# A change to a kernel

A Trainium2 kernel in raw Bass. Each change is traced through the code before it is run; then its result is given, and at the end why.

## The inputs

From the reference program:

~~~python
kernel_name = 'mk_seq_postln_d2_jaxref_r8_1ad02a'
~~~

The reference program's inputs, by name, type and shape:

~~~text
L0_attn_x: float32 [4, 512, 256]
L0_attn_Wq: float32 [256, 256]
L0_attn_Wk: float32 [256, 256]
L0_attn_Wv: float32 [256, 256]
L0_attn_Wo: float32 [256, 256]
L0_attn_Wb: float32 [256, 16]
L0_ffn_amp_w: float32 [256, 256]
L0_ffn_amp_b: float32 [256]
L0_ffn_ph_w: float32 [256, 256]
L0_ffn_ph_b: float32 [256]
L0_ffn_ent_w: float32 [2, 256, 1024]
L0_ffn_ent_b: float32 [2, 1024]
L0_ffn_ent_pw: float32 [2, 1024, 256]
L0_ffn_ent_pb: float32 [2, 256]
L0_ffn_path_w: float32 [2, 2, 256, 256]
L0_ffn_path_b: float32 [2, 2, 256]
L0_ffn_phase: float32 [2, 2, 256]
L0_ffn_ln3_g: float32 [2, 256]
L0_ffn_ln3_b: float32 [2, 256]
L0_ffn_ln4_g: float32 [2, 256]
L0_ffn_ln4_b: float32 [2, 256]
L1_attn_c_attn_w: float32 [288, 256]
L1_attn_c_attn_b: float32 [288]
L1_attn_c_proj_w: float32 [256, 256]
L1_attn_c_proj_b: float32 [256]
L1_ffn_Wg: float32 [256, 8]
L1_ffn_W: float32 [8, 256, 256]
L1_ffn_b: float32 [8, 256]
~~~

## The kernel

This version passes the check below. Parts that the changes do not touch are left out, as marked.

~~~python
from contextlib import ExitStack
import numpy as np
import concourse.bass as bass
from concourse import mybir
ALU = mybir.AluOpType
ACT = mybir.ActivationFunctionType
AX = mybir.AxisListType
F32 = mybir.dt.float32
BF16 = mybir.dt.bfloat16
P = 128
B, N, D, H = 4, 512, 256, 16
HD = D // H
KD = D // P
R = 32
NT = N // R
G4 = 4
NG = NT // G4
HG = H // 4
CH = 16
# ... lines 20 to 22 left out
NGRP = B * HG
E = 8
PI = float(np.pi)
# ... lines 26 to 30 left out
    def sem(name):
        held.append(nc.alloc_semaphore(prefix + name))
        return held[-1]
    return sem
def bcast(ap, dims):
    return bass.AP(tensor=ap.tensor, offset=ap.offset, ap=[list(ap.ap[0])] + [list(d) for d in dims])
# ... lines 37 to 41 left out
def phase_qkv(nc, g):
    with ExitStack() as ctx:
        sb = lambda n, s, d=F32: ctx.enter_context(nc.sbuf_tensor(n, s, d))
        sem = semaphores(nc, ctx, "")
        WC = 3 * D + H
# ... lines 47 to 51 left out
        qp = sb("q_slot_rows", [P, G4, H, 32])
        QKT = [g.rows32k[:, 8 * 2 * D:].rearrange("p (x b i) -> p x b i", x=8, b=B), sb("q_kb_T", [P, 8, B, P])]
        cosT, sinT = sb("rope_cos", [P, NT, HD]), sb("rope_sin", [P, NT, HD])
        ss = sb("k_sumsq", [P, G4, H])
# ... lines 56 to 62 left out
        ps = g.ps
# ... lines 64 to 66 left out
        def store_heads(eng, q, x, r0, n):
            eng.dma_start(g.heads_d[x, r0:r0 + n].rearrange("p (x b n) -> p (x b) n", x=HG, b=B)[:, :, q * P:(q + 1) * P],
                          QKT[q % 2][r0:r0 + n, 4 * x:4 * x + 4, :, :].rearrange("p x b n -> p (x b) n")).then_inc((g.q_st, g.k_st)[x][q % 2], 16)
        @block.sync
        def _(sp):
            def load_x(q):
                for b in range(B):
                    sp.dma_start(g.X[R * b:R * b + R, G4 * q:G4 * q + G4, :], x_d[b, P * q:P * q + P].rearrange("(c i) d -> i c d", i=R)).then_inc(ld_x[q], 16)
            sp.dma_start(g.idf[:, :], g.ident_d).then_inc(ld_i, 16)
# ... lines 76 to 91 left out
        def _(act):
# ... lines 93 to 105 left out
            def k_operands(c):
                q, o = c // G4, c % G4 * R
                act.wait_ge(kT_ps, c + 1)
                nc.scalar.copy(g.KT[:, :, c, :], ps[:, 6, :].rearrange("p (g m) -> p g m", g=HG)).then_inc(kk_sb, 1)
                if q >= 2 and c % G4 == 0:
                    act.wait_ge(g.k_st[q % 2], 16 * 4 * (q // 2))
                nc.scalar.copy(QKT[q % 2][:, 4:8, :, o:o + R], ps[:, 6, :].rearrange("p (x b i) -> p x b i", x=4, b=B)).then_inc(kk_sb, 1)
# ... lines 113 to 120 left out
            def k_rows(q):
                act.wait_ge(kn_ok, q + 1)
                nc.scalar.copy(g.VK[:, q * G4:(q + 1) * G4, :, HD:2 * HD], g.KBP[:, q * G4:(q + 1) * G4, :, 0:HD]).then_inc(kr_ok, 1)
# ... lines 124 to 141 left out
        def rope_views(q):
            rs = slice(q % 2 * G4, q % 2 * G4 + G4)
            return qk[:, rs, :].rearrange("p c (h e) -> p c h e", e=HD), t2[:, :, :].rearrange("p c (h e) -> p c h e", e=HD)
        def sines(engine, q, h):
            qv, t2v = rope_views(q)
            for lo, hi in ((0, 8), (8, 0)):
                sv = bcast(sinT[:, q * G4:(q + 1) * G4, lo:lo + 8], [[HD, G4], [0, H], [1, 8]])
                engine.tensor_tensor(t2v[:, :, h:h + H, lo:lo + 8], qv[:, :, h:h + H, hi:hi + 8], sv, ALU.mult).then_inc(sin_ok, 1)
        def key_rows(eng, engine, q):
            gs = slice(q * G4, (q + 1) * G4)
# ... lines 152 to 154 left out
            engine.tensor_tensor(g.KBP[:, gs, :, 0:HD], kv, bcast(ss[:, :, :], [[H, G4], [1, H], [0, HD]]), ALU.mult).then_inc(kn_ok, 1)
            eng.wait_ge(kn_ok, q + 1)
            eng.wait_ge(beta_ok, 2 * q + 2)
            engine.tensor_tensor(g.KBP[:, gs, :, HD:2 * HD], g.KBP[:, gs, :, 0:HD], bcast(g.beta[:, gs, :], [[H, G4], [1, H], [0, HD]]), ALU.mult).then_inc(kb_ok, 1)
        @block.vector
        def _(dve):
# ... lines 161 to 163 left out
            def evac(c):
                dve.wait_ge(v_ps, c + 1)
                nc.vector.tensor_copy(g.VK[:, c, :, 0:HD], ps[:, 4 + c % 2, 0:D].rearrange("p (h e) -> p h e", h=H))
                nc.vector.tensor_copy(g.beta[:, c, :], ps[:, 4 + c % 2, D:D + H]).then_inc(v_sb, 1)
            def q_operands(c):
                q, o = c // G4, c % G4 * R
# ... lines 170 to 172 left out
                nc.vector.tensor_copy(QKT[q % 2][:, 0:4, :, o:o + R], ps[:, 7, :].rearrange("p (x b i) -> p x b i", x=4, b=B)).then_inc(qt_sb, 1)
            def cosines_and_sums(q):
# ... lines 175 to 179 left out
                cv = bcast(cosT[:, q * G4:(q + 1) * G4, :], [[HD, G4], [0, 2 * H], [1, HD]])
                nc.vector.tensor_tensor(t1[:, :, :].rearrange("p c (h e) -> p c h e", e=HD), rope_views(q)[0], cv, ALU.mult).then_inc(cos_ok, 1)
# ... lines 182 to 185 left out
                if q == LAST:
                    dve.wait_ge(ss_ok, q + 1)
                    sines(nc.vector, q, H)
            def beta_steps(q):
                be = g.beta[:, q * G4:(q + 1) * G4, :]
                dve.wait_ge(bexp, q + 1)
                nc.vector.tensor_scalar(be, be, 0.5, 0.5, ALU.mult, ALU.add).then_inc(beta_ok, 1)
                dve.wait_ge(beta_ok, 2 * q + 1)
                nc.vector.reciprocal(be, be).then_inc(beta_ok, 1)
            def keys(q):
                rs = slice(q % 2 * G4, q % 2 * G4 + G4)
# ... lines 197 to 226 left out
        def _(pool):
            pool.wait_ge(ld_c, 32)
            for q in range(NG):
                rs = slice(q % 2 * G4, q % 2 * G4 + G4)
# ... lines 231 to 233 left out
                nc.gpsimd.tensor_tensor(t2[:, :, D:], qk[:, rs, D:], qk[:, rs, D:], ALU.mult).then_inc(sq_ok, 1)
                sines(nc.gpsimd, q, 0)
                if q < LAST:
                    pool.wait_ge(ss_ok, q + 1)
                    sines(nc.gpsimd, q, H)
                    key_rows(pool, nc.gpsimd, q)
        @block.tensor
        def _(pe):
            pe.wait_ge(ld_i, 16)
            def xpose(c):
# ... lines 244 to 247 left out
                for k in range(KD):
                    last = nc.tensor.transpose(ps[:, c % 2, k * P:(k + 1) * P], g.X[:, c, k * P:(k + 1) * P], g.idf[:, :])
                last.then_inc(xT_ps, 1)
            def project(c):
# ... lines 252 to 260 left out
                for k in range(KD):
                    last = nc.tensor.matmul(ps[:, 4 + c % 2, 0:D + H], xT[:, c % G4, k, :], w[:, k, 2 * D:], start=(k == 0), stop=(k == KD - 1))
                last.then_inc(v_ps, 1)
            def q_heads(c):
# ... lines 265 to 267 left out
                for x in range(HG):
                    last = nc.tensor.transpose(ps[:, 7, x * P:(x + 1) * P], qp[:, c % G4, 4 * x:4 * x + 4, :].rearrange("p h e -> p (h e)"), g.idf[:, :])
                last.then_inc(qT_ps, 1)
            def k_heads(c):
# ... lines 272 to 274 left out
                for x in range(HG):
                    last = nc.tensor.transpose(ps[:, 6, x * P:(x + 1) * P], g.KBP[:, c, 4 * x:4 * x + 4, :].rearrange("p h e -> p (h e)"), g.idf[:, :])
                last.then_inc(kT_ps, 1)
            xpose(0)
            for c in range(NT + KLAG):
                if c + 1 < NT:
                    xpose(c + 1)
                if c < NT:
                    project(c)
                if QLAG <= c < NT + QLAG:
                    q_heads(c - QLAG)
                if KLAG <= c:
                    k_heads(c - KLAG)
# ... lines 288 to 302 stand in the diff
        H2 = H // 2
        AT = g.rows32k[:, :].rearrange("p (x f c n) -> p x f c n", x=2, f=2, c=NT)
        L = sb("block_A", [P, 2, CH, H2, CH])
        T = sb("block_inv", [P, 2, CH, H2, CH])
        tmp = sb("update", [P, 64 * H2])
        bl = sb("block_beta", [P, CH, H])
        NP, NT4, STEPS = NT // 2, NT // 4, 2 * (CH - 1)
        TD = [t.rearrange("p (c x h i) -> p c x h i", c=4, x=2 * B, h=H2) for t in (g.rows32k[:, 0:4 * P * H2], g.rows32k[:, 4 * P * H2:8 * P * H2],
                                                                                   L[:, :, :, :, :].rearrange("p x j h i -> p (x j h i)"))]
# ... lines 312 to 316 left out
        ld, start_ok = sem("chain_consts_loaded"), sem("chain_start")
        td_zero, td_ld, uw_ps = sem("inv_diagonals_zeroed"), [sem(f"inv_diagonal_loaded{i}") for i in range(3)], sem("uw_psum")
        block = ctx.enter_context(nc.Block())
        def diagonal(copy, u, b):
            r, x, c = slice(R * b, R * b + R), u // NP, u % NP * 2
            src = ps[r, 4 * (u % 2):4 * (u % 2) + 4, :].rearrange("p j (y m) -> p j y m", y=4)[:, :, :, R * b:R * b + R].rearrange("p j y (f m) -> p f y j m", f=2)
            return copy(AT[r, x, :, c:c + 2, :].rearrange("p f c (q j m) -> p f (c q) j m", q=2, j=4), src)
        def uw_rows(copy, u):
            x, c = u // NP, u % NP * 2
            return copy(UW[:, 2 * x:2 * x + 2, c:c + 2, :], ps[:, u % 4, :].rearrange("p (c q m) -> p q c m", c=2, q=2))
        def load_blocks(eng, x, hf):
            for i in range(2):
                eng.wait_ge(gram_st[2 * x + i], 16)
            for b in range(B):
                p0 = 2 * NT * b + hf
                src = bass.AP(tensor=g.gram_d.tensor, offset=((x * P + R * b + CH * hf) * 2 + hf) * NT * P, ap=[[P, NT], [2 * NT * P, CH], [1, P]])
                eng.dma_start(L[p0:p0 + 2 * NT - 1:2, x, :, :, :].rearrange("p j h i -> p j (h i)"), src).then_inc(l_ok[x], 16)
        def load_inverse(eng, n, hf):
# ... lines 335 to 339 left out
            for b in range(B):
                r0, p0 = R * b + CH * hf, 2 * NT * b + 8 * t + hf
                src = bass.AP(tensor=g.inv_d.tensor, offset=(x * P + p0) * CH * P, ap=[[P, CH], [2 * CH * P, 4], [1, P]])
                eng.dma_start(TD[BUF[n]][r0:r0 + CH, :, 2 * b + hf, :, :].rearrange("p c h i -> p c (h i)"), src).then_inc(td_ld[BUF[n]], 16)
# ... lines 344 to 351 left out
        def _(pe):
# ... lines 353 to 365 left out
            for u in range(2 * NP):
# ... lines 367 to 371 left out
                for cc in range(2):
                    for q in range(2):
                        for j in range(4):
                            last = nc.tensor.matmul(ps[SLOT * j:SLOT * j + SLOT, u % 4, (2 * cc + q) * P:(2 * cc + q + 1) * P],
                                                    g.VK[:, u % NP * 2 + cc, 4 * (2 * x + q) + j, :], TD[BUF[n]][:, u % 2 * 2 + cc, :, 4 * q + j, :], start=True, stop=True)
                last.then_inc(uw_ps, 1)
        @block.vector
        def _(dve):
# ... lines 380 to 386 left out
            for x in range(2):
                dve.wait_ge(l_ok[x], 16 * 2 * B)
                for j in range(0, CH, 4):
                    lj = L[:, x, j:j + 4, :, j + 1:]
                    nc.vector.tensor_tensor(lj, lj, bcast(bl[:, j:j + 4, H2 * x:H2 * x + H2], [[H, 4], [1, H2], [0, CH - 1 - j]]), ALU.mult).then_inc(la_ok, 1)
                if x == 0:
                    dve.wait_ge(t_init, CH + 1)
                for j in range(CH - 1):
                    n_m, n_i = j + 1, CH - 1 - j
                    t = bcast(tmp[:, :], [[H2 * n_i, n_m], [n_i, H2], [1, n_i]])
                    a = bcast(L[:, x, j, :, j + 1:], [[0, n_m], [CH, H2], [1, n_i]])
                    tj = bcast(T[:, x, 0:1, :, j:j + 1], [[H2 * CH, n_m], [CH, H2], [0, n_i]])
                    ti = T[:, x, 0:n_m, :, j + 1:]
                    if j == 0:
                        dve.wait_ge(la_ok, CH // 4 * (x + 1))
                    if j or x:
                        dve.wait_ge(t_step, STEPS * x + 2 * j)
                    nc.vector.tensor_tensor(t, a, tj, ALU.mult).then_inc(t_step, 1)
# ... lines 405 to 429 left out
                uw_rows(nc.scalar.copy, u).then_inc(uw_ok[1], 1)
                if u == NP + 1:
                    load_inverse(act, 7, 1)
        @block.gpsimd
        def _(pool):
            for i in range(2):
                heads_stored(pool, g, i)
            nc.gpsimd.memset(T[:, :, :, :, :], 0.0).then_inc(t_init, 1)
# ... lines 438 to 452 stand in the diff
        def _(sp):
            for i in range(2):
                heads_stored(sp, g, i)
            sp.wait_ge(g.beta_st, 16)
            for b in range(B):
                for hf in range(2):
                    src = bass.AP(tensor=g.beta_d.tensor, offset=(R * b + CH * hf) * NT * H, ap=[[H, NT], [NT * H, CH], [1, H]])
                    p0 = 2 * NT * b + hf
                    sp.dma_start(bl[p0:p0 + 2 * NT - 1:2, :, :], src).then_inc(bl_ok, 16)
            for y in range(4):
                x, o = y // 2, y % 2 * NT // 2
                for i in range(2):
                    sp.wait_ge(at_ok[i], 8 * (y + 1))
                sp.dma_start(g.gram_d[x, :, :, o * P:(o + NT // 2) * P], AT[:, x, :, o:o + NT // 2, :].rearrange("p f c n -> p f (c n)")).then_inc(gram_st[y], 16)
                if y == 1:
                    load_blocks(sp, 0, 0)
                    load_blocks(sp, 0, 1)
            load_blocks(sp, 1, 0)
            sp.dma_start(eye[:, :], g.chain_d[:, 0:2 * HD]).then_inc(ld, 16)
            sp.dma_start(minus[:, :], g.chain_d[:, 2 * HD:2 * HD + 2]).then_inc(ld, 16)
            sp.dma_start(half[:, :], g.chain_d[:, 2 * HD + 2:2 * HD + 4]).then_inc(ld, 16)
            for x in range(2):
                sp.wait_ge(t_step, STEPS * (x + 1))
                sp.dma_start(g.inv_d[x], T[:, x, :, :, :].rearrange("p m h i -> p (m h i)")).then_inc(inv_st, 16)
# ... lines 477 to 494 stand in the diff
                    if s:
                        pe.wait_ge(is_ok[f], 2 * s)
# ... lines 497 to 504 stand in the diff
                        pe.wait_ge(vn_ok[f], s + 1)
# ... lines 506 to 526 stand in the diff
            for s in range(NB2):
# ... lines 528 to 536 stand in the diff
            act.wait_ge(ones_ok, 1)
# ... lines 538 to 565 stand in the diff
ROWS = [[(3, 0)], [(1, 0)], [(1, 0)], [(3, 0)], [(2, 0), (0, 384)], [(2, 0), (0, 384)]]
UNITS = 6
PTW = 1280
PV_AT = {1: [(0, 0)], 2: [(1, 512)], 3: [(2, 1024)], 4: [(3, 896)]}
def row_units(G, k):
    n = (G + 1, k + 3) if k < 3 else (G + 2, k - 3)
    return [n] if 0 <= n[0] < NGRP else []
ROW_ORDER = []
for _G in range(-2, NGRP):
# ... lines 575 to 579 left out
def load_heads(eng, g, b):
    eng.dma_start(g.QS[:, b % g.NS, :, :], g.heads_d[0].rearrange("p (x b n) -> p x b n", x=HG, b=B)[:, :, b, :]).then_inc(g.heads_ld[b], 16)
    for j in range(4):
        load_keys(eng, g, b, j)
def load_keys(eng, g, b, j):
    r = slice(SLOT * j + HD, SLOT * j + 2 * HD)
    eng.dma_start(g.KS[r, b % g.NS, :, :], g.heads_d[1, r].rearrange("p (x b n) -> p x b n", x=HG, b=B)[:, :, b, :]).then_inc(g.heads_ld[b], 16)
def phase_attention(nc, g, name, OT, QT, KT, streamed, max_row, va):
    with ExitStack() as ctx:
        sb = lambda n, s, d=F32: ctx.enter_context(nc.sbuf_tensor(f"{name}_{n}", s, d))
        sem = semaphores(nc, ctx, f"{name}_")
        ps = g.ps
        PT = sb("probs", [P, 2, 4, PTW])
        QM = sb("q_and_max", [P, 2, N])
        mx = sb("neg_max_rows", [P, 2, 4, P])
        junk = sb("masked_scores", [P, 2, 2, N], BF16)
        zero_ok, row_ps, row_ok = sem("max_rows_zeroed"), sem("score_rows_psum"), sem("row_unit_done")
# ... lines 597 to 604 left out
        def _(sp):
            if streamed:
                for b in range(g.NS, B):
                    sp.wait_ge(e_ps, 2 * UNITS * HG * (b - g.NS + 1))
# ... lines 609 to 612 left out
        def _(pe):
            def scoresT(G, u, i, part):
                b, gq, j = G // HG, G % HG, 2 * (u % 2) + i
# ... lines 616 to 623 left out
                w = N - kb * P
                r = slice(SLOT * j, SLOT * j + SLOT)
                mm = nc.tensor.matmul(ps[:, e_bank(G, u, i), o:o + w], KT(b, gq)[r, kb * P:(kb + 1) * P], QM[r, G % 2, kb * P:N], start=True, stop=True)
                if part == len(KEYS[u // 2]) - 1:
                    mm.then_inc(e_ps, 1)
            def rows(G, u, i, part):
                b, gq, j = G // HG, G % HG, 2 * (u % 2) + i
                if part == 0 and i == 0:
                    if ROW_AT[G, u] >= 2:
                        pe.wait_ge(row_ok, ROW_AT[G, u] - 1)
                    if streamed and u == 0 and gq == 0:
                        pe.wait_ge(g.heads_ld[b], 16 * (5 if b else 6))
                t, o = ROWS[u][part]
                w = (t + 1) * P
                r = slice(SLOT * j, SLOT * j + SLOT)
# ... lines 639 to 641 left out
            def maxT(G):
                pe.wait_ge(row_ok, max(ROW_AT[G, UNITS] - 1, ROW_AT[G, UNITS - 1] + 1))
                for t in range(4):
                    last = nc.tensor.transpose(ps[:, row_bank(G, UNITS, 0), t * P:(t + 1) * P], mx[:, G % 2, t, :], g.idf[:, :])
                last.then_inc(row_ps, 1)
            def pv(G, kb, o):
                b, gq = G // HG, G % HG
# ... lines 649 to 652 left out
                w = N - kb * P
                for j in range(4):
                    last = nc.tensor.matmul(ps[SLOT * j:SLOT * j + SLOT, PV_BANK, kb * P:N], va(b, kb, 4 * gq + j), PT[:, G % 2, j, o:o + w], start=(kb == 0), stop=(kb == 3))
                if kb == 3:
                    last.then_inc(pv_ok, 1)
            pe.wait_ge(zero_ok, 1)
# ... lines 659 to 675 left out
        def _(dve):
            nc.vector.memset(mx[:, :, :, :], 0.0).then_inc(zero_ok, 1)
            dve.wait_ge(zero_ok, 1)
            for n, (G, u) in enumerate(ROW_ORDER):
                b, gq = G // HG, G % HG
                dve.wait_ge(row_ps, n + 1)
                if u < UNITS:
                    h0 = 2 * (u % 2)
                    for t, o in ROWS[u]:
                        w = (t + 1) * P
                        for i in range(2):
                            out = mx[:, G % 2, t, SLOT * (h0 + i) + max_row:SLOT * (h0 + i) + max_row + 1]
                            last = nc.vector.tensor_tensor_reduce(out=junk[:, ROW_AT[G, u] % 2, i, o:o + w], in0=ps[:, row_bank(G, u, i), o:o + w], in1=g.maskq[:, N - w:N], scale=-1.0,
# ... lines 689 to 695 left out
        def _(act):
            def out_group(G):
                b, gq = G // HG, G % HG
                act.wait_ge(pv_ok, G + 1)
                nc.scalar.copy(OT[:, gq, :, R * b:R * b + R], ps[:, PV_BANK, :].rearrange("p (c i) -> p c i", c=NT)).then_inc(ot_sb, 1)
# ... lines 701 to 721 left out
class LayerNorm:
    def __init__(self, nc, ctx, name, eps):
        self.nc = nc
        sb = lambda n, s: ctx.enter_context(nc.sbuf_tensor(f"{name}_{n}", s, F32))
        sem = semaphores(nc, ctx, f"{name}_")
        self.eps = eps
        self.st, self.mv, self.sd, self.rs = sb("stats", [P, 4, 6]), sb("mean_var", [P, 4, 2]), sb("std", [P, 4, 1]), sb("rstd", [P, 4, 1])
        self.nm, self.nm_ok = sb("neg_mean_rstd", [P, 4, 1]), sem("neg_mean_rstd_ok")
        self.st_ok, self.mv_ok, self.sd_ok, self.rs_ok, self.y_ok = sem("stats_ok"), sem("mean_var_ok"), sem("std_ok"), sem("rstd_ok"), sem("normalized")
    def stats(self, dve, n, x):
# ... lines 732 to 734 left out
        nc.vector.bn_stats(self.st[:, s, :], x).then_inc(self.st_ok, 1)
    def mean_var(self, dve, n):
        dve.wait_ge(self.st_ok, n + 1)
        self.nc.vector.bn_aggr(self.mv[:, n % 4, :], self.st[:, n % 4, :]).then_inc(self.mv_ok, 1)
# ... lines 739 to 746 left out
    def shift(self, dve, n):
        s = n % 4
        dve.wait_ge(self.rs_ok, n + 1)
        self.nc.vector.scalar_tensor_tensor(out=self.nm[:, s, :], in0=self.mv[:, s, 0:1], scalar=-1.0, in1=self.rs[:, s, :],
                                            op0=ALU.mult, op1=ALU.mult).then_inc(self.nm_ok, 1)
# ... lines 752 to 755 left out
    def apply(self, dve, n, out, x):
        s = n % 4
        dve.wait_ge(self.rs_ok, n + 1)
        self.nc.vector.tensor_scalar(out, x, self.mv[:, s, 0:1], self.rs[:, s, :], ALU.subtract, ALU.mult).then_inc(self.y_ok, 1)
def phase_out_proj(nc, g, OT):
    with ExitStack() as ctx:
        sb = lambda n, s, d=F32: ctx.enter_context(nc.sbuf_tensor(f"l1p_{n}", s, d))
        sem = semaphores(nc, ctx, "l1p_")
        ps = g.ps
        W, bias = g.cpT, g.cpb
        rec, on, onT = sb("inv_sum", [P, 2, H]), sb("heads", [P, 2, D]), sb("headsT", [P, 2, KD, P])
# ... lines 767 to 780 left out
        def _(pe):
            def rows(c):
                if c >= 2:
                    pe.wait_ge(on_ok, c - 1)
                for q in range(HG):
                    last = nc.tensor.transpose(ps[:, c % 2, q * P:(q + 1) * P], OT[:, q, c, :], g.idf[:, :])
                last.then_inc(o_ps, 1)
            def headsT(c):
# ... lines 789 to 791 left out
                for k in range(KD):
                    last = nc.tensor.transpose(ps[:, 2 + c % 2, k * P:(k + 1) * P], on[:, c % 2, k * P:(k + 1) * P], g.idf[:, :])
# ... lines 794 to 801 left out
            def xpose(c):
# ... lines 803 to 805 left out
                for k in range(KD):
                    last = nc.tensor.transpose(ps[:, 6, k * P:(k + 1) * P], g.X[:, c, k * P:(k + 1) * P], g.idf[:, :])
# ... lines 808 to 830 left out
        def _(dve):
            def heads(c):
# ... lines 833 to 835 left out
                v = ps[:, c % 2, :].rearrange("p (h e) -> p h e", h=H)
                nc.vector.reciprocal(rec[:, c % 2, :], v[:, :, HD]).then_inc(rec_ok, 1)
                dve.wait_ge(rec_ok, c + 1)
                nc.vector.tensor_tensor(on[:, c % 2, :].rearrange("p (h e) -> p h e", h=H), v[:, :, 0:HD],
                                        bcast(rec[:, c % 2, :], [[1, H], [0, HD]]), ALU.mult).then_inc(on_ok, 1)
# ... lines 841 to 903 left out
def phase_proj_weights(nc, g, OT):
    KF = 4 * D // P
    with ExitStack() as ctx:
        sb = lambda n, s, d=F32: ctx.enter_context(nc.sbuf_tensor(f"l0p_{n}", s, d))
        sem = semaphores(nc, ctx, "l0p_")
        ps = g.ps
# ... lines 910 to 942 left out
        def _(pe):
# ... lines 944 to 973 left out
            def columns():
                pe.wait_ge(g.early_ld, 16 * EARLY_LOADS)
                nc.tensor.transpose(bank("cols")[:, 0:NVEC], g.vec_rows[0:NVEC, :], g.idf[0:NVEC, 0:NVEC]).then_inc(w_ps, 1)
# ... lines 977 to 988 left out
            def ent_product(l, m):
# ... lines 990 to 994 left out
                nc.tensor.matmul(o[:, m * P:(m + 1) * P], g.idf[:, :], g.idf[:, :], start=False, stop=True).then_inc(w_ps, 1)
# ... lines 996 to 1122 left out
        def _(dve):
            def heads(c):
# ... lines 1125 to 1130 left out
                nc.vector.tensor_tensor(on[:, c % 2, :].rearrange("p (h e) -> p h e", h=H), hv[:, :, 0:HD], bcast(rec[:, c % 2, :], [[1, H], [0, HD]]), ALU.mult).then_inc(on_ok, 1)
# ... lines 1132 to 1177 left out
            def path_weights(l):
                o = ready(f"mod{l}")
                dve.wait_ge(g.path_ld, 16 * 4)
                nc.vector.tensor_tensor(pw[:, l, 0, :, :], pw[:, l, 0, :, :], bcast(o[:, 0:D], [[0, KD], [1, D]]), ALU.mult).then_inc(path_st, 1)
                nc.vector.tensor_tensor(pw[:, l, 1, :, :], pw[:, l, 1, :, :], bcast(o[:, D:], [[0, KD], [1, D]]), ALU.mult).then_inc(free(f"mod{l}"), 1)
# ... lines 1183 to 1186 left out
                for k in range(KD):
                    wd = Wf[:, 2 * l + 1, k, k * P:(k + 1) * P]
                    nc.vector.tensor_tensor(wd, wd, g.idf[:, :], ALU.add).then_inc(path_st, 1)
            def fold(s):
# ... lines 1191 to 1196 left out
                nc.vector.tensor_scalar(wm[:, s, :], wm[:, s, :], 1.0 / D, None, ALU.mult).then_inc(mean_st, 1)
# ... lines 1198 to 1228 left out
            def inner_products():
# ... lines 1230 to 1232 left out
                nc.vector.tensor_tensor(g.KQ[:, :], o[:, 6 * KD:6 * KD + NQUAD], fac[:, :], ALU.mult).then_inc(quad_st, 1)
# ... lines 1234 to 1346 left out
        def _(pool):
# ... lines 1348 to 1350 left out
            nc.gpsimd.tensor_tensor(cen[:, 0, :], cen[:, 0, :], g.idf[:, :], ALU.add).then_inc(const_ok, 1)
# ... lines 1352 to 1369 left out
def phase_ffn(nc, g):
    with ExitStack() as ctx:
        sb = lambda n, s, d=F32: ctx.enter_context(nc.sbuf_tensor(f"ffn_{n}", s, d))
        sem = semaphores(nc, ctx, f"ffn_")
        ps = g.ps
# ... lines 1375 to 1380 left out
        S, sT = sb("deviations", [P, NT, SLOT]), sb("deviationsT", [P, 2, P])
# ... lines 1382 to 1486 left out
        def _(act):
            def l1_weights(j):
# ... lines 1489 to 1496 left out
                elif j == 2:
                    nc.scalar.copy(g.wq[:, :, HG, :, 0:HD], bass.AP(tensor=src.tensor, offset=src.offset, ap=[list(src.ap[0]), [P, KD], [0, 4], [1, HD]]))
                    nc.scalar.copy(g.wq[:, :, HG, 0:2, V_ROW:V_ROW + HD // 2], src[:, :, HD:2 * HD].rearrange("p k (s e) -> p k s e", s=2)).then_inc(t_sb, 1)
                else:
                    nc.scalar.copy(g.cpT[:, :, (j - 3) * P:(j - 2) * P], src).then_inc(t_sb, 1)
            def l1_x(c):
                n = L1T + 5 + c
                act.wait_ge(t_ps, n + 1)
                nc.scalar.copy(g.xT1[:, :, :, c * R:(c + 1) * R], ps[:, n % 2, 0:KD * P].rearrange("p (k b i) -> p k b i", k=KD, b=B)).then_inc(t_sb, 1)
# ... lines 1506 to 1593 left out
        def _(dve):
# ... lines 1595 to 1601 left out
            def angle(q):
                gs = slice(q * G4, (q + 1) * G4)
                dve.wait_ge(sg_ok, 2 * q + 1)
                nc.vector.tensor_scalar(U[:, gs, :], Z[:, gs, D:], -1.0, 0.5, ALU.mult, ALU.add).then_inc(ar_ok, 1)
                dve.wait_ge(ar_ok, 2 * q + 1)
                nc.vector.tensor_tensor(Z[:, gs, D:], Z[:, gs, D:], U[:, gs, :], ALU.max).then_inc(ar_ok, 1)
            def amplitude(q):
# ... lines 1609 to 1611 left out
                nc.vector.tensor_tensor(U[:, gs, :], Z[:, gs, D:], Z[:, gs, 0:D], ALU.mult).then_inc(h0_ok, 1)
# ... lines 1613 to 1615 left out
            def variance(q, s):
# ... lines 1617 to 1645 left out
                if s == 4:
                    dve.wait_ge(sr_ok, 3 * q + 3)
                    step(nc.vector.scalar_tensor_tensor(out=e4[:, gs], in0=s3, scalar=EPS_LN, in1=s3, op0=ALU.mult, op1=ALU.mult))
            def last_rows(c):
# ... lines 1650 to 1652 left out
                nc.vector.scalar_tensor_tensor(out=U[:, c, :], in0=ps[:, y_bank(c), 0:D], scalar=rs[:, c:c + 1], in1=g.gb_last[:, 0, :], op0=ALU.mult, op1=ALU.mult).then_inc(hz_ok, 1)
# ... lines 1654 to 1698 left out
def load_l1_qkv(sp, g):
# ... lines 1700 to 1708 left out
    for j in range(4):
        for x in range(HG + 1):
            o = HD * (4 * x + j) if x < HG else D
            sp.dma_start(g.qk_bias[SLOT * j:SLOT * j + HD, x:x + 1], bass.AP(tensor=cb.tensor, offset=o, ap=[[1, HD], [1, 1]])).then_inc(g.l1_ld, 16)
    for s in range(2):
        r = SLOT * s + V_ROW
        sp.dma_start(g.qk_bias[r:r + HD // 2, HG:HG + 1], bass.AP(tensor=cb.tensor, offset=D + HD + HD // 2 * s, ap=[[1, HD // 2], [1, 1]])).then_inc(g.l1_ld, 16)
    sp.dma_start(g.cpb[:, :], rows_bcast(d["L1_attn_c_proj_b"], 0, D)).then_inc(g.l1_ld, 16)
L1_LOADS = 5 + 4 * (HG + 1) + 3
def phase_l1_qkv(nc, g):
    with ExitStack() as ctx:
        sem = semaphores(nc, ctx, f"l1q_")
        ps = g.ps
        q_ps, q_sb, v_ps, v_ok, one = sem("qT_psum"), sem("qT_sbuf"), sem("v_psum"), sem("v_ok"), sem("ones")
        block = ctx.enter_context(nc.Block())
        UNIT = [(b, x) for b in range(B) for x in (HG, 0, 1, 2, 3)]
        @block.tensor
        def _(pe):
            def values(b):
                pe.wait_ge(q_sb, (HG + 1) * b + 1)
                if b >= 2:
                    pe.wait_ge(v_ok, b - 1)
                for t in range(4):
                    last = nc.tensor.transpose(ps[:, 6 + b % 2, t * P:(t + 1) * P], g.KT1[:, b, t * P:(t + 1) * P], g.idf[:, :])
# ... lines 1733 to 1742 left out
        def _(act):
            for u, (b, x) in enumerate(UNIT):
                act.wait_ge(q_ps, u + 1)
                dst = g.QT1[:, x, b, :] if x < HG else g.KT1[:, b, :]
# ... lines 1747 to 1754 left out
def phase_moe(nc, g):
    with ExitStack() as ctx:
        sb = lambda n, s, d=F32: ctx.enter_context(nc.sbuf_tensor(f"moe_{n}", s, d))
        sem = semaphores(nc, ctx, f"moe_")
        ps = g.ps
# ... lines 1760 to 1770 left out
        st = g.out_stored
# ... lines 1772 to 1777 left out
        def _(sp):
            for c in range(NT):
                sp.wait_ge(ln.y_ok, c + 1)
                for b in range(B):
                    sp.dma_start(g.out[b, c * R:(c + 1) * R, :], g.X[R * b:R * b + R, c, :]).then_inc(st, 16)
            sp.wait_ge(st, 16 * B * NT)
        @block.tensor
        def _(pe):
# ... lines 1786 to 1804 left out
            for q in range(NG):
                if q >= 2:
                    pe.wait_ge(ct_sb, q - 1)
                for j in range(G4):
                    last = nc.tensor.transpose(ps[0:E, q % 2, j * P:(j + 1) * P], cb[:, q * G4 + j, :], g.idf[:, :])
# ... lines 1810 to 1829 left out
        def _(dve):
            per_tile = lambda t: bcast(t[:, :], [[1, NT], [0, E]])
# ... lines 1832 to 1839 left out
            nc.vector.scalar_tensor_tensor(out=rk[:, :, :], in0=lg[:, :, :], scalar=0.0, in1=bcast(order[:, :], [[0, NT], [1, E]]),
                                           op0=ALU.is_equal, op1=ALU.mult).then_inc(gt, 1)
# ... lines 1842 to 1850 left out
            nc.vector.tensor_tensor(cb[:, :, :], rk[:, :, :], per_tile(sm), ALU.mult).then_inc(cb_ok, 1)
            dve.wait_ge(cb_ok, 1)
            def add(c):
# ... lines 1854 to 1858 left out
                for e in range(E):
# ... lines 1860 to 1863 left out
                    nc.vector.scalar_tensor_tensor(out=acc[:, s, :], in0=ps[:, YB[n % len(YB)], (e % 2) * D:(e % 2 + 1) * D], scalar=cb[:, c, e:e + 1],
                                                   in1=acc[:, s, :], op0=ALU.mult, op1=ALU.add).then_inc(a_ok, 1)
# ... lines 1866 to 1876 left out
def program(nc, g, upto=99):
    with ExitStack() as ctx:
        sb = lambda n, s, d=F32: ctx.enter_context(nc.sbuf_tensor(n, s, d))
        g.ps = ctx.enter_context(nc.psum_tensor("psum", [P, 8, 512], F32))
        g.out_stored = ctx.enter_context(nc.semaphore("output_stored"))
        g.X = sb("x_rows", [P, NT, D])
        g.idf = sb("identity", [P, P])
# ... lines 1884 to 1888 left out
        g.heads_ld = [ctx.enter_context(nc.semaphore(f"heads_loaded{i}")) for i in range(B)]
# ... lines 1890 to 1892 left out
        g.VN = rows32k[:, :].rearrange("p (b k n) -> p b k n", b=B, k=4)
        with ExitStack() as c2:
            sb2 = lambda n, s, d=F32: c2.enter_context(nc.sbuf_tensor(n, s, d))
            g.VK = sb2("v_and_k_rows", [P, NT, H, 2 * HD])
            g.KBP = sb2("kb_slot_rows", [P, NT, H, SLOT])
            g.KT = sb2("kT", [P, HG, NT, P])
            g.beta = sb2("beta", [P, NT, H])
# ... lines 1900 to 1906 left out
        g.qk_bias = sb("qk_bias", [P, HG + 1])
        late = [0, KD * B * N]
        for n in (KD * (HG + 1) * 4 * SLOT, KD * D, B * 4 * 2 * HD):
# ... lines 1910 to 1912 left out
        g.wq = part(1).rearrange("p (k x j e) -> p k x j e", k=KD, x=HG + 1, j=4)
        g.cpT, g.VA1 = part(2).rearrange("p (k n) -> p k n", k=KD), part(3).rearrange("p (t e) -> p t e", e=2 * HD)
        g.l1_ld, g.ffn_ld, g.path_ld, g.early_ld = (ctx.enter_context(nc.semaphore(n)) for n in ("l1_params_loaded", "ffn_params_loaded", "path_weights_loaded", "ent_weights_loaded"))
        with ExitStack() as c2:
            sb2 = lambda n, s, d=F32: c2.enter_context(nc.sbuf_tensor(n, s, d))
            OT = g.OT0 = sb2("l0_heads_out", [P, HG, NT, P])
            g.ew, g.epw, g.vec_rows = sb2("ent_w", [P, 2, KD, 4 * D]), sb2("ent_pw", [P, 2, 4 * D // P, D]), sb2("vector_rows", [NVEC, P])
            with g.ring:
                phase_attention(nc, g, "l0", OT, lambda b, gq: g.QS[:, b % g.NS, gq, :], lambda b, gq: g.KS[:, b % g.NS, gq, :], True, 0,
                                lambda b, kb, h: g.VN[:, b, kb, 32 * h:32 * h + 32])
# ... lines 1923 to 1936 left out
        with ExitStack() as c2:
            sb2 = lambda n, s, d=F32: c2.enter_context(nc.sbuf_tensor(n, s, d))
            OT = sb2("l1_heads_out", [P, HG, NT, P])
            with ExitStack() as c3:
                g.QT1 = c3.enter_context(nc.sbuf_tensor("l1_q_heads", [P, HG, B, N], F32, side="right"))
                g.KT1 = c3.enter_context(nc.sbuf_tensor("l1_k_heads", [P, B, N], F32, side="right"))
                phase_l1_qkv(nc, g)
                phase_attention(nc, g, "l1", OT, lambda b, gq: g.QT1[:, gq, b, :], lambda b, gq: g.KT1[:, b, :], False, HD, lambda b, kb, h: g.VA1[:, 4 * b + kb, :])
            phase_out_proj(nc, g, OT)
            if upto <= 5:
                return
        phase_moe(nc, g)
def consts():
    low = np.float32(-3e38)
    q, k = np.arange(P)[:, None], np.arange(P)[None, :]
    slot, slot_head = np.arange(P)[:, None] % SLOT, np.arange(P)[:, None] // SLOT
    col, head = np.arange(2 * HD)[None, :] % HD, np.arange(2 * HD)[None, :] // HD
    inv = (1.0 / (np.float32(10000.0) ** (np.arange(0, HD, 2, dtype=np.float32) / np.float32(HD)))).astype(np.float32)
    th = (np.arange(N, dtype=np.float32)[:, None] * inv).astype(np.float32)
    cos, sin = np.cos(th), np.sin(th)
    lay = lambda a: np.ascontiguousarray(np.tile(a.reshape(NT, R, HD).transpose(1, 0, 2), (B, 1, 1)), dtype=np.float32)
    return {
        "ident": np.eye(P, dtype=np.float32),
        "maskq": np.concatenate([np.zeros((P, N - P), np.float32), np.where(k > q, low, np.float32(0))], 1),
        "chain": np.concatenate([np.where((slot < HD) & (slot_head % 2 == head) & (slot == col), 1, 0), np.where((slot_head % 2 == np.arange(2)[None, :]) & (slot >= HD), -1, 0),
                                 np.arange(P)[:, None] % R // CH == np.arange(2)[None, :]], 1).astype(np.float32),
        "ones": np.ones((1, N), np.float32),
        "slot_one": np.tile((np.arange(P)[:, None] % SLOT == HD) & (np.arange(HG + 1)[None, :] == HG), 1).astype(np.float32),
        "cos": lay(np.concatenate([cos, cos], 1)), "sin": lay(np.concatenate([-sin, sin], 1)),
    }
_INS = ["L0_attn_x", "L0_attn_Wq", "L0_attn_Wk", "L0_attn_Wv", "L0_attn_Wo", "L0_attn_Wb", "L0_ffn_amp_w", "L0_ffn_amp_b",
        "L0_ffn_ph_w", "L0_ffn_ph_b", "L0_ffn_ent_w", "L0_ffn_ent_b", "L0_ffn_ent_pw", "L0_ffn_ent_pb", "L0_ffn_path_w",
        "L0_ffn_path_b", "L0_ffn_phase", "L0_ffn_ln3_g", "L0_ffn_ln3_b", "L0_ffn_ln4_g", "L0_ffn_ln4_b",
        "L1_attn_c_attn_w", "L1_attn_c_attn_b", "L1_attn_c_proj_w", "L1_attn_c_proj_b", "L1_ffn_Wg", "L1_ffn_W", "L1_ffn_b"]
def build(nc, arrays, upto=99):
    g = Ctx()
# ... lines 1973 to 1975 left out
    g.ident_d, g.maskq_d, g.slot_one_d, g.chain_d, g.ones_d, g.cos_d, g.sin_d = (d[n] for n in ("ident", "maskq", "slot_one", "chain", "ones", "cos", "sin"))
    g.out = nc.dram_tensor("out_0_dram", (B, N, D), F32, kind="ExternalOutput").ap()
    scratch = lambda n, s, t: nc.dram_tensor(n, s, t, kind="Internal").ap()
    g.heads_d = scratch("heads_scratch", (2, P, HG * B * N), F32)
    g.gram_d, g.inv_d = scratch("gram_scratch", (2, P, 2, NT * P), F32), scratch("inverse_scratch", (2, P, CH * P), F32)
    g.beta_d = scratch("beta_scratch", (P, NT * H), F32)
    program(nc, g, upto)
def kernel(**inputs):
# ... lines 1984 to 1986 left out
    arrays = {n: np.ascontiguousarray(inputs[n]) for n in _INS}
# ... lines 1988 to 1991 left out
~~~

## The check

Each version is built for the chip and then run in the instruction-level simulator with its race detector on. The run must end, and the outputs must be finite and agree with the reference within bounds. A version can fail by a data race, a semaphore race, a deadlock, NaN or inf, wrong values, a read of memory that it has not written, or a refusal by the build. The simulator fills memory that was never written with NaN and refuses most reads of bytes that still belong to an earlier tile. The race detector takes semaphore waits and drains, with what follows from them, as order. Queue order serves between TensorE's matmuls and transposes, except in the row-tile case below; on another engine it does not order a compute instruction's write after an earlier compute instruction's read, whatever the distance. It also counts as data races, when nothing orders them, two engines on one PSUM bank and 32-partition quadrant, reads included; two matmuls from different row tiles of one tiling mode into one bank and quadrant; and two Pool instructions in which different Q7 cores both read or both write the same 16 partitions, the cores being counted from each operand's start partition. A wait on an engine's compute instruction covers its earlier compute instructions. Most reads of SBUF or PSUM bytes last written under another tensor's name are refused, padding included.

## Change 1, to the kernel above

~~~diff
--- before.py
+++ after.py
@@ -288,15 +288,16 @@
 def phase_delta(nc, g):
     ps = g.ps
     UW = g.KT
-    NV, NB2 = 3, 2 * NT
+    NV, NB2 = 4, 2 * NT
     with ExitStack() as both:
         sb = lambda n, s, d=F32: both.enter_context(nc.sbuf_tensor(n, s, d))
-        VA = sb("v_new", [P, NV, H, 2 * HD])
-        IS = sb("eye_and_state", [P, 2, B, 2, 2, HD])
+        VA = g.VK[:, :, :, :].rearrange("p c h e -> p (c h e)")[:, 0:NV * 2 * N].rearrange("p (v f x q b n) -> p v f x q b n", v=NV, f=2, x=2, q=2, b=B)
+        VC = sb("v_new_and_ones", [P, 2, H, 2 * HD])
+        IS = sb("eye_and_state", [P, 2, 2, B, 2, HD])
         eye, minus, half = sb("slot_eye", [P, 2 * HD]), sb("slot_minus_one", [P, 2]), sb("half_rows", [P, 2])
-        delta_blocks(nc, g, ps, UW, VA, IS, eye, minus, half)
-        delta_scan(nc, g, ps, UW, VA, IS, minus, half, NV, NB2)
-def delta_blocks(nc, g, ps, UW, VA, IS, eye, minus, half):
+        delta_blocks(nc, g, ps, UW, VC, IS, eye, minus, half)
+        delta_scan(nc, g, ps, UW, VA, VC, IS, minus, half, NV, NB2)
+def delta_blocks(nc, g, ps, UW, VC, IS, eye, minus, half):
     with ExitStack() as ctx:
         sb = lambda n, s, d=F32: ctx.enter_context(nc.sbuf_tensor(n, s, d))
         sem = semaphores(nc, ctx, "")
@@ -438,15 +439,14 @@
             pool.wait_ge(t_init, 1)
             for m in range(CH):
                 nc.gpsimd.memset(T[:, :, m, :, m], 1.0).then_inc(t_init, 1)
-            nc.gpsimd.memset(VA[:, :, :, :], 1.0).then_inc(start_ok, 1)
+            nc.gpsimd.memset(VC[:, :, :, :], 1.0).then_inc(start_ok, 1)
             for x in range(2):
                 for i in range(2):
                     pool.wait_ge(gram_st[2 * x + i], 16)
                 nc.gpsimd.memset(g.rows32k[:, 4 * P * H2 * x:4 * P * H2 * (x + 1)], 0.0).then_inc(td_zero, 1)
             pool.wait_ge(ld, 48)
             for f in range(2):
-                for q in range(2):
-                    nc.gpsimd.tensor_copy(IS[:, f, :, :, q, :], bcast(eye[:, :], [[0, B], [HD, 2], [1, HD]])).then_inc(start_ok, 1)
+                nc.gpsimd.tensor_copy(IS[:, f, :, :, :, :].rearrange("p q b j e -> p (q b) (j e)"), bcast(eye[:, :], [[0, 2 * B], [1, 2 * HD]])).then_inc(start_ok, 1)
             pool.wait_ge(t_step, 2 * STEPS)
             nc.gpsimd.memset(L[:, :, :, :, :], 0.0).then_inc(td_zero, 1)
         @block.sync
@@ -477,18 +477,19 @@
                 for n in range(NT4 * x, NT4 * x + NT4):
                     load_inverse(sp, n, 0)
             sp.wait_ge(ld, 48)
-def delta_scan(nc, g, ps, UW, VA, IS, minus, half, NV, NB2):
+def delta_scan(nc, g, ps, UW, VA, VC, IS, minus, half, NV, NB2):
     with ExitStack() as ctx:
         sem = semaphores(nc, ctx, "")
         mask_ld, ones_ok = sem("mask_loaded"), sem("ones_rows")
         g.maskq = g.forever.enter_context(nc.sbuf_tensor("mask_q_rows", [P, N], F32, side="right"))
         g.QS, g.KS = (g.ring.enter_context(nc.sbuf_tensor(n, [P, g.NS, HG, N], F32, side="right")) for n in ("q_heads", "kb_heads"))
         is_ok, vn_ps, vn_ok, su_ps = ([sem(f"{n}{f}") for f in range(2)] for n in ("eye_and_state", "v_new_psum", "v_new_rows", "state_psum"))
-        va_out = [sem(f"v_new_stored{i}") for i in range(NV)]
+        vc_ok, vc_out, zero_ok = sem("v_new_chunk"), [sem(f"v_new_stored{i}") for i in range(2)], sem("psum_zeroed")
         block = ctx.enter_context(nc.Block())
-        VO = 2 * 2 * HD
+        W2, WB = 2 * HD, 2 * HD * B
         @block.tensor
         def _(pe):
+            pe.wait_ge(zero_ok, 1)
             for s in range(NB2):
                 c = s // 2
                 for f in range(2):
@@ -497,8 +498,8 @@
                     for q in range(2):
                         for x in range(2):
                             for b in range(B):
-                                last = nc.tensor.matmul(ps[R * b:R * b + R, 4 * f + x, VO + 2 * HD * q:VO + 2 * HD * (q + 1)],
-                                                        UW[64 * x:64 * x + 64, 2 * f + q, c, R * b:R * b + R], IS[64 * x:64 * x + 64, f, b, :, q, :], start=True, stop=True)
+                                last = nc.tensor.matmul(ps[R * b:R * b + R, 4 + 2 * f + x, WB * q + W2 * b:WB * q + W2 * (b + 1)],
+                                                        UW[64 * x:64 * x + 64, 2 * f + q, c, R * b:R * b + R], IS[64 * x:64 * x + 64, f, q, b, :, :], start=True, stop=True)
                     last.then_inc(vn_ps[f], 1)
                 if s + 1 < NB2:
                     for f in range(2):
@@ -506,21 +507,20 @@
                         for q in range(2):
                             for x in range(2):
                                 h0 = 4 * (2 * f + q) + 2 * x
-                                for b in range(B):
-                                    last = nc.tensor.matmul(ps[64 * x:64 * x + 64, 4 * f + b, 0:VO].rearrange("p (j q e) -> p j q e", j=2, q=2)[:, :, q, :],
-                                                            g.KBP[R * b:R * b + R, c, h0:h0 + 2, :].rearrange("p h e -> p (h e)"), VA[R * b:R * b + R, s % NV, h0:h0 + 2, 0:HD],
-                                                            start=True, stop=True)
+                                last = nc.tensor.matmul(ps[64 * x:64 * x + 64, f, WB * q:WB * (q + 1)], g.KBP[:, c, h0:h0 + 2, :].rearrange("p h e -> p (h e)"),
+                                                        VA[:, s % NV, f, x, q, :, :].rearrange("p b n -> p (b n)"), start=True, stop=True)
                         last.then_inc(su_ps[f], 1)
         @block.vector
         def _(dve):
+            nc.vector.memset(ps[:, 4:8, 0:2 * WB], 0.0).then_inc(zero_ok, 1)
             for s in range(1, NB2):
                 for f in range(2):
                     if s > 1:
                         dve.wait_ge(is_ok[f], 2 * s - 2)
                     dve.wait_ge(su_ps[f], s)
                     for j in range(2):
-                        st = IS[:, f, :, j, :, :].rearrange("p b q e -> p b (q e)")
-                        nc.vector.scalar_tensor_tensor(out=st, in0=ps[:, 4 * f:4 * f + 4, 2 * HD * j:2 * HD * (j + 1)], scalar=minus[:, j:j + 1], in1=st,
+                        st = IS[:, f, :, :, j, :].rearrange("p q b e -> p (q b) e")
+                        nc.vector.scalar_tensor_tensor(out=st, in0=ps[:, f, 0:2 * WB].rearrange("p (g j e) -> p g j e", j=2, e=HD)[:, :, j, :], scalar=minus[:, j:j + 1], in1=st,
                                                        op0=ALU.mult, op1=ALU.add).then_inc(is_ok[f], 1)
         @block.scalar
         def _(act):
@@ -528,9 +528,8 @@
                 for f in range(2):
                     act.wait_ge(vn_ps[f], s + 1)
                     if s >= NV:
-                        act.wait_ge(va_out[s % NV], 16 * B * (s // NV))
-                    nc.scalar.activation(VA[:, s % NV, 8 * f:8 * f + 8, 0:HD].rearrange("p (q x j) e -> p q x j e", q=2, x=2),
-                                         ps[:, 4 * f:4 * f + 2, VO:2 * VO].rearrange("p x (q j e) -> p q x j e", q=2, j=2), ACT.Copy,
+                        act.wait_ge(vc_ok, B * ((s - NV) // 2 + 1))
+                    nc.scalar.activation(VA[:, s % NV, f, :, :, :, :].rearrange("p x q b n -> p x (q b n)"), ps[:, 4 + 2 * f:6 + 2 * f, 0:2 * WB], ACT.Copy,
                                          scale=half[:, s % 2:s % 2 + 1]).then_inc(vn_ok[f], 1)
             for i in range(2):
                 heads_stored(act, g, i)
@@ -538,28 +537,39 @@
             load_heads(act, g, 1)
         @block.gpsimd
         def _(pool):
+            def chunk(c):
+                for f in range(2):
+                    pool.wait_ge(vn_ok[f], 2 * c + 2)
+                if c >= 2:
+                    pool.wait_ge(vc_out[c % 2], 16 * B * (c // 2))
+                for b in range(B):
+                    r = slice(R * b, R * b + R)
+                    out = VC[r, c % 2, :, 0:HD].rearrange("p (f q x j) e -> p f q x j e", f=2, q=2, x=2)
+                    for f in range(2):
+                        v0, v1 = (VA[r, (2 * c + i) % NV, f, :, :, b, :].rearrange("p x q (j e) -> p q x j e", j=2) for i in range(2))
+                        last = nc.gpsimd.tensor_tensor(out[:, f, :, :, :, :], v0, v1, ALU.add)
+                        if f == 1:
+                            last.then_inc(vc_ok, 1)
             nc.gpsimd.memset(g.KS[:, :, :, :], 1.0).then_inc(ones_ok, 1)
             for i in range(2):
                 heads_stored(pool, g, i)
             pool.wait_ge(ones_ok, 1)
-            for i in range(2):
-                pool.wait_ge(vn_ok[1], 14 + 4 * i)
-                pool.dma_start(g.QS[:, 0, 2 * i:2 * i + 2, :], g.heads_d[0].rearrange("p (x b n) -> p x b n", x=HG, b=B)[:, 2 * i:2 * i + 2, 0, :]).then_inc(g.heads_ld[0], 16)
-            for j in range(4):
-                pool.wait_ge(vn_ok[1], 21 + j)
-                load_keys(pool, g, 0, j)
+            for c in range(NT):
+                chunk(c)
+                if c in (6, 8):
+                    x = c - 6
+                    pool.dma_start(g.QS[:, 0, x:x + 2, :], g.heads_d[0].rearrange("p (x b n) -> p x b n", x=HG, b=B)[:, x:x + 2, 0, :]).then_inc(g.heads_ld[0], 16)
+                if 10 <= c < 14:
+                    load_keys(pool, g, 0, c - 10)
         @block.sync
         def _(sp):
             sp.dma_start(g.maskq[:, :], g.maskq_d).then_inc(mask_ld, 16)
-            for s in range(NB2):
-                c, hf = s // 2, s % 2
-                for f in range(2):
-                    sp.wait_ge(vn_ok[f], s + 1)
+            for c in range(NT):
                 for b in range(B):
-                    i0, r0 = R * (c % 4) + CH * hf, R * b + CH * hf
-                    sp.dma_start(g.VN[i0:i0 + CH, b, c // 4, :], VA[r0:r0 + CH, s % NV, :, :].rearrange("p h e -> p (h e)")).then_inc(va_out[s % NV], 16)
-            for i in range(NV):
-                sp.wait_ge(va_out[i], 16 * B * len(range(i, NB2, NV)))
+                    sp.wait_ge(vc_ok, B * c + b + 1)
+                    sp.dma_start(g.VN[R * (c % 4):R * (c % 4) + R, b, c // 4, :], VC[R * b:R * b + R, c % 2, :, :].rearrange("p h e -> p (h e)")).then_inc(vc_out[c % 2], 16)
+            for i in range(2):
+                sp.wait_ge(vc_out[i], 16 * B * NT // 2)
             sp.wait_ge(mask_ld, 16)
 KEYS = [[(0, 0)], [(1, 512), (3, 896)], [(2, 1024)]]
 SPAN = [(0, 512), (512, 512), (1024, 256)]
~~~

### Trace

1. Inventory, in diff order.
 - `phase_delta`: `NV` goes from 3 to 4. `VA` becomes a view of `g.VK`, `VC` is a new tile, and `IS` is reordered to [f, q, b, j, e].
 - `delta_blocks`: the ones memset moves to `VC`. `IS` is filled by one copy per `f`, so `start_ok` reaches 3 instead of 5.
 - `delta_scan` semaphores: `va_out` is replaced by `vc_ok`, `vc_out[2]` and `zero_ok`.
 - PE: v matmuls go to banks 4 to 7. State matmuls go to banks 0 and 1 with a contraction over all 128 rows.
 - DVE: a memset of banks 4 to 7 is added, and the state update has new views.
 - ACT: one activation over two banks, with a `vc_ok` wait.
 - Pool: `chunk` adds the two halves into `VC`. SP: one store per (c, b).

2. Sizes of the alias. `VK` holds 16·16·32 = 8192 floats per partition, and the view takes 4·2·512 = 4096. Divided by v4·f2·x2·q2·b4 = 128, that leaves n = 32 = (j e). The bytes keep the tensor name `v_and_k_rows`. Is VK still needed? Its last printed reader is the u/w matmul in `delta_blocks`. In the scan, ACT first waits on `vn_ps[f]`, which PE raises after those matmuls in its own program order, and a wait on PE covers its earlier instructions. The write is ordered.

3. Space. The old `VA` took 3·512·4 = 6144 bytes, `VC` takes 4096, and `IS` stays at 512 floats. The total shrinks.

4. `IS` start values. `eye` is [P, 32] in (j e) order. The copy gives [P, 8, 32] against `[[0, 2 * B], [1, 2 * HD]]`, so every (q, b) receives the same (j e) block as before. Could a reader wait for `start_ok` at 5? No printed line waits on it. Some lines of `delta_blocks` are left out, so this is not settled there. The values are first read in the next block.

5. v matmuls. The operands are `UW[64x.., 2f+q, c, 32b..]` (K=64, M=32) and `IS[64x.., f, q, b]` (N=32). Output is rows 32b of bank 4+2f+x, columns 128q+32b. Row tile x=0 writes banks 4 and 6, x=1 writes 5 and 7, so different row tiles never share a bank. Different b are different quadrants, and q=0 and q=1 in one quadrant come from the same row tile.

6. What stands in the off-diagonal blocks? `nc.vector.memset(ps[:, 4:8, 0:2 * WB], 0.0)` covers columns 0..255 of all four banks, and PE waits `zero_ok` first. The Trainium skill's PSUM page says a first-in-group matmul clears bits, not data, and that bytes it does not write stay readable. So the zeros survive all 32 steps, and ACT reads 0 there, times `half` in {0, 1}.

7. ACT. Input [P, 2, 256] from banks 4+2f and 5+2f; output is x with stride 256 and 256 contiguous elements. Order is (x, q, b, n) on both sides. Each slot and f is fully written.

8. State matmul. lhsT is `KBP[:, c, h0:h0+2, :]`: 128 rows, 64 columns. The rhs has 128 columns (b n). Since VA rows of batch b are nonzero only in column block b, the sum over 128 rows gives each batch its own product. `half` zeroes the other 16 rows. Output lands in bank f, columns 128q+32b+(j e), rows 64x. There is a single row tile, with x choosing different quadrants.

9. DVE update. `ps[:, f, 0:256]` as (g=8, j=2, e=16) has g = 4q+b. `st` is [P, 8, 16] with (q b) merged at stride 32. They agree, and `minus[:, j]` selects the head's rows. The in-place operand is identical to the output.

10. Scan ordering.
 - s=0: V writes banks 4 to 7, ACT reads them, S waits `vn_ok` ≥ 1 and writes banks 0 and 1, DVE raises `is_ok` to 2.
 - s=1: V waits `is_ok` ≥ 2, which also frees bank f for S. V's rewrite of banks 4 to 7 follows the earlier `vn_ok` wait of S.
 - s=31: V runs and S is skipped.
 - DVE writes `IS` only after `su_ps[f]`, which follows V's read on PE.

11. VA reuse. At s=4, slot 0, ACT waits `vc_ok` ≥ 4·(0+1) = 4, meaning chunk 0 has been read for all b. At s=5 it waits for 4 (slot 1, chunk 0), at s=6 for 8 (chunk 1), and at s=31 for 4·14 = 56 (chunk 13, steps 26 and 27; slot 3 held step 27). PE's old reads are covered by `vn_ps` ≥ s+1.

12. Pool `chunk`. It waits both `vn_ok` ≥ 2c+2, so both halves exist. At c=2 it waits `vc_out[0]` ≥ 64, exactly chunk 0's four stores; at c=15, `vc_out[1]` ≥ 64·7 = 448, seven earlier odd chunks. No later store on that semaphore can be in flight, since SP needs `vc_ok` from this chunk. The increment on f=1 covers the f=0 add. Head index is 8f+4q+2x+j on both sides, and the masked halves add to full rows.

13. Q7 cores. Operands at start 32b with 32 partitions always use the first two cores on those partitions. The `KS` memset uses other cores there, but `pool.wait_ge(ones_ok, 1)` separates it. The `VC` memset lies in the earlier block.

14. Is the add a legal operand? Output and inputs are written with four free dims, q, x, j, e. The Trainium skill names an `s3s3d3_tt` layout of three 3-D patterns for the Vector engine. Input strides are q 128, x 256, j 16, e 1: j and e merge to 32 contiguous elements, leaving three. Output strides are 128, 64, 32, 1: q, x and j merge to 8×32, leaving two. Each pattern therefore describes an access of at most three free dims. It fits if dims are merged one operand at a time, which no printed line shows; this remains the weak spot. Data are fp32 in SBUF, so Pool may read them.

15. SP and loads. SP waits `vc_ok` ≥ 4c+b+1, from 1 to 64. The store puts 32 rows at 32·(c%4), as the two old half stores did. `VC` columns HD.. stay at 1.0. The final waits are 16·4·16//2 = 512 = 8·4·16. Head loads issue at c=6, 8 and 10 to 13, six in all, matching the wait of 16·6 for b=0.

16. Cycle check. ACT at s=4 needs chunk 0, which needs only `vn_ok` ≥ 2. Chunk 2 needs the stores of chunk 0, which need only `vc_ok`. No loop closes.

17. Weighing. No race, value or hang fault was found. The block-diagonal reading of zeros is the riskiest new access, closed by the `zero_ok` memset and wait. The residual risks are the four-dim Pool add at build time and an unseen `start_ok` wait. The forecast is a pass.

Verdict before the run: it passes the check (chance of passing: 73 in 100).

### Result

The version passed the check. It also gave the right result on a Trainium2 chip.

## Why change 1 passed

A near version failed with a data race:

~~~text
PsumBankConflict: PSUM bank conflict (core 0): DVE READ(psum) and the earlier PE WRITE(psum) both use PSUM bank 0, partitions 0-31, and nothing orders them: the earlier instruction is PE instruction #769 and engine DVE is only synchronized with PE instructions through #764.
Prior Instruction I-1962 :  PE Matmult out=[dt.float32@psum_set+192:[[4096, 128], [1, 64]]] in=[dt.float32@v_new_set+192:[[1024, 32], [1, 64]], dt.float32@kb_slot_rows_set+384:[[8192, 32], [1, 128]]] start_tensor_calc=False stop_tensor_calc=False tile_size=(32, 128) tile_position=(0, 0) 
[cut]
~~~

From that version to this one (the hunks that bear on the fault; 10 others are left out):

~~~diff
--- before.py
+++ after.py
@@ -485,19 +485,20 @@
         g.QS, g.KS = (g.ring.enter_context(nc.sbuf_tensor(n, [P, g.NS, HG, N], F32, side="right")) for n in ("q_heads", "kb_heads"))
         is_ok, vn_ps, vn_ok, su_ps = ([sem(f"{n}{f}") for f in range(2)] for n in ("eye_and_state", "v_new_psum", "v_new_rows", "state_psum"))
-        vc_ok, vc_out = sem("v_new_chunk"), [sem(f"v_new_stored{i}") for i in range(2)]
+        vc_ok, vc_out, zero_ok = sem("v_new_chunk"), [sem(f"v_new_stored{i}") for i in range(2)], sem("psum_zeroed")
         block = ctx.enter_context(nc.Block())
-        W4 = 4 * HD
+        W2, WB = 2 * HD, 2 * HD * B
         @block.tensor
         def _(pe):
-            for b in range(B):
-                nc.tensor.matmul(ps[:, b, 0:4 * W4], g.idf[:, :], IS[:, :, b, :, :], start=True, stop=False)
+            pe.wait_ge(zero_ok, 1)
             for s in range(NB2):
                 c = s // 2
                 for f in range(2):
                     if s:
-                        pe.wait_ge(is_ok[f], s)
+                        pe.wait_ge(is_ok[f], 2 * s)
                     for q in range(2):
-                        for b in range(B):
-                            last = nc.tensor.matmul(ps[R * b:R * b + R, 4 + 2 * f + q, 0:W4], UW[:, 2 * f + q, c, R * b:R * b + R], IS[:, f, b, q, :], start=True, stop=True)
+                        for x in range(2):
+                            for b in range(B):
+                                last = nc.tensor.matmul(ps[R * b:R * b + R, 4 + 2 * f + x, WB * q + W2 * b:WB * q + W2 * (b + 1)],
+                                                        UW[64 * x:64 * x + 64, 2 * f + q, c, R * b:R * b + R], IS[64 * x:64 * x + 64, f, q, b, :, :], start=True, stop=True)
                     last.then_inc(vn_ps[f], 1)
                 if s + 1 < NB2:
@@ -505,16 +506,21 @@
                         pe.wait_ge(vn_ok[f], s + 1)
                         for q in range(2):
-                            h0 = 4 * (2 * f + q)
-                            for b in range(B):
-                                last = nc.tensor.matmul(ps[:, b, (2 * f + q) * W4:(2 * f + q + 1) * W4], g.KBP[R * b:R * b + R, c, h0:h0 + 4, :].rearrange("p h e -> p (h e)"),
-                                                        VA[R * b:R * b + R, s % NV, h0:h0 + 4, :].rearrange("p h e -> p (h e)"), start=False, stop=(s + 2 == NB2))
+                            for x in range(2):
+                                h0 = 4 * (2 * f + q) + 2 * x
+                                last = nc.tensor.matmul(ps[64 * x:64 * x + 64, f, WB * q:WB * (q + 1)], g.KBP[:, c, h0:h0 + 2, :].rearrange("p h e -> p (h e)"),
+                                                        VA[:, s % NV, f, x, q, :, :].rearrange("p b n -> p (b n)"), start=True, stop=True)
                         last.then_inc(su_ps[f], 1)
         @block.vector
         def _(dve):
+            nc.vector.memset(ps[:, 4:8, 0:2 * WB], 0.0).then_inc(zero_ok, 1)
             for s in range(1, NB2):
                 for f in range(2):
+                    if s > 1:
+                        dve.wait_ge(is_ok[f], 2 * s - 2)
                     dve.wait_ge(su_ps[f], s)
-                    nc.vector.tensor_tensor(IS[:, f, :, :, :], ps[:, 0:B, 2 * f * W4:2 * (f + 1) * W4].rearrange("p b (q n) -> p b q n", q=2),
-                                            bcast(sign[:, :], [[0, B], [0, 2], [1, W4]]), ALU.mult).then_inc(is_ok[f], 1)
+                    for j in range(2):
+                        st = IS[:, f, :, :, j, :].rearrange("p q b e -> p (q b) e")
+                        nc.vector.scalar_tensor_tensor(out=st, in0=ps[:, f, 0:2 * WB].rearrange("p (g j e) -> p g j e", j=2, e=HD)[:, :, j, :], scalar=minus[:, j:j + 1], in1=st,
+                                                       op0=ALU.mult, op1=ALU.add).then_inc(is_ok[f], 1)
         @block.scalar
         def _(act):
~~~

The easiest place to break was the state update: DVE reads half `f` while PE goes on with the other half. The near version wrote `ps[:, b, (2 * f + q) * W4:(2 * f + q + 1) * W4]`, so both halves shared banks 0 to 3 in different columns, and DVE waited only for `su_ps[f]`.

Its message names a matmul at `psum+192`, 64 columns wide, with `v_new_set+192` and `kb_slot_rows_set+384`. With `W4` at 64 that is f=1, q=1, b=0, in bank 0. DVE was synchronized through #764. PE #769 is five later, which fits four q=0 matmuls and then this one, so the DVE read is half f=0, released by `su_ps[0]`; a read of half f=1 would have waited for `su_ps[1]`, which comes after #769.

This version writes `ps[64 * x:64 * x + 64, f, WB * q:WB * (q + 1)]` and reads `ps[:, f, 0:2 * WB]`, so half 0 uses bank 0 and half 1 bank 1. The same half is rewritten only after `pe.wait_ge(is_ok[f], 2 * s)`, which follows both DVE updates.

The deciding rule, from the check and the message, is that two engines on one bank and quadrant need an order even in disjoint columns. The Trainium skill's PSUM page reports the same collision measured on trn2. The near version's chip run: not run.

The trace in hindsight. The forecast was right. Steps 8 and 10 decide it: "Output lands in bank f", and `is_ok` frees that bank before its rewrite. They do not spell out that DVE may read one half's bank while PE writes the other's; step 17 put the risk in the zeroed blocks instead.

Step 13: "The `KS` memset uses other cores there" is false for b=0, where both operands start at partition 0 and cores 0 and 1 serve partitions 0 to 31 in each. It holds for b=1 to 3.

Step 14 applied a Vector layout to a Pool add by guess; the pass shows that the four-dim view builds. Steps 2 and 4 rested on left-out lines of `delta_blocks`; the pass settles the `start_ok` and `VK` doubts.

To carry over. When a change regroups PSUM outputs, check for each reader's wait which matmuls may still be running, and whether any of them writes the same bank and 32-partition quadrant, even in other columns.
